# A change to a kernel

A Trainium2 kernel in raw Bass. Each change is traced through the code before it is run; then its result is given, and at the end why.

## The inputs

From the reference program:

~~~python
kernel_name = 'mk_cond_resid_d4_seqx_r8_704b70'
~~~

The reference program's inputs, by name, type and shape:

~~~text
x: float32 [8, 128, 512]
itok_B_0_7: int32 [8]
itok_B_0_2: int32 [8]
itok_Bx16_0_63: int32 [8, 16]
itok_B_207_1644: int32 [8]
itok_B_0_23: int32 [8]
L0_cond_W: float32 [512, 512]
L0_cond_Wr: float32 [8, 512]
L0_cond_A: float32 [8, 16, 512]
L0_cond_B: float32 [8, 512, 16]
L1_cond_W: float32 [512, 512]
L1_cond_lora_A: float32 [5, 512, 32]
L1_cond_lora_B_w: float32 [512, 32]
L2_cond_Wq: float32 [4096, 512]
L2_cond_Wk: float32 [1024, 512]
L2_cond_Wv: float32 [1024, 512]
L2_cond_Wo: float32 [512, 4096]
L2_cond_q_norm_w: float32 [128]
L2_cond_k_norm_w: float32 [128]
L2_cond_k_cache: float32 [64, 32, 8, 128]
L2_cond_v_cache: float32 [64, 32, 8, 128]
L3_cond_W: float32 [512, 512]
L3_cond_b: float32 [512]
L3_cond_lora_As: float32 [32, 512, 16]
L3_cond_lora_Bs: float32 [32, 16, 512]
~~~

## The kernel

This version passes the check below. Parts that the changes do not touch are left out, as marked.

~~~python
from contextlib import ExitStack
import numpy as np
import concourse.bass as bass
from concourse import mybir
FP32 = mybir.dt.float32
FP32R = mybir.dt.float32r
BF16 = mybir.dt.bfloat16
I32 = mybir.dt.int32
U32 = mybir.dt.uint32
ALU = mybir.AluOpType
ACT = mybir.ActivationFunctionType
B, T, DM = 8, 128, 512
P = 128
KC = DM // P
E, R0 = 8, 16
R1, R3 = 32, 16
HQ, HK, D = 32, 8, 128
REP = HQ // HK
PAGES, PSIZE, NPP = 64, 32, 16
L = NPP * PSIZE
NK = L + T
KT = NK // P
# ... lines 23 to 25 left out
LANG_BIAS, SCALING0, SCALING1, SCALING3 = 5.0, 2.0, 0.5, 2.0
MASKED = -1e30
WG = 5120
NPIECE = 8
WPIECE = WG // NPIECE
W_Q, W_KV, W_O = 0, KC * REP * D, KC * (REP * D + 2 * D)
W_BASE0, W_AR, W_BASE1, W_BASE3 = 0, KC * DM, W_O, W_O
# ... lines 33 to 37 left out
ROUND = float(1.5 * 2**23)
PI_BELOW = float(np.float32(3.1415925))
def ge(eng, sem, value):
    if isinstance(value, int) and value <= 0:
        return
    eng.wait_ge(sem, value)
def wait_apart(eng, sem, value, passed):
    eng.wait_ge(sem, value)
    if not isinstance(value, int):
        eng.sem_inc(passed, 1)
def matmul3(pe, out, lhs, rhs, start, stop):
    pe.matmul(out, lhs[0], rhs[0], start=start, stop=False)
    pe.matmul(out, lhs[0], rhs[1], start=False, stop=False)
    return pe.matmul(out, lhs[1], rhs[0], start=False, stop=stop)
def f32(ap):
    return ap.bitcast(FP32)
def build(nc, x, xT, W, a1, b1, a3, b3, bcat0, bias3, kv_cache, table, q_w, k_w, inv_freq, ids, out):
    ctx = ExitStack()
    with ctx:
        def sb(name, shape, dt=FP32):
            return ctx.enter_context(nc.sbuf_tensor(name, shape, dt))
        def sem(name):
            return ctx.enter_context(nc.semaphore(name))
        resid = sb("resid", [P, B, DM])
        xTr = sb("xTr", [P, B, KC, T])
        WH = sb("WH", [P, 2 * WG], FP32R)
        WL = sb("WL", [P, 2 * WG], FP32R)
        Wraw = sb("Wraw", [P, WPIECE])
        ident = sb("ident", [P, P])
# ... lines 67 to 73 stand in the diff
        neg_half = sb("neg_half", [P, 8])
        XH = sb("XH", [P, KC, T], FP32R)
        XL = sb("XL", [P, KC, T], FP32R)
        KV = sb("KV", [P, KT, 2 * D])
        VH = sb("VH", [P, KT, D], FP32R)
        VL = sb("VL", [P, KT, D], FP32R)
        KTH = sb("KTH", [P, NK], FP32R)
        KTL = sb("KTL", [P, NK], FP32R)
        QTH = sb("QTH", [P, REP * T], FP32R)
        QTL = sb("QTL", [P, REP * T], FP32R)
        rt1 = sb("rt1", [P, (REP + 1) * D])
        rt2 = sb("rt2", [P, (REP + 1) * D])
        roped = sb("roped", [P, (REP + 1) * D])
        knew = sb("knew", [P, D])
        S = sb("S", [P, REP, NK])
        PH = sb("PH", [P, 3, REP * T], FP32R)
        PL = sb("PL", [P, 3, REP * T], FP32R)
        OH = sb("OH", [P, REP * T], FP32R)
        OL = sb("OL", [P, REP * T], FP32R)
        squares = sb("squares", [P, (REP + 1) * D], BF16)
        ssq = sb("ssq", [P, REP + 1])
        var = sb("var", [P, REP + 1])
        rstd = sb("rstd", [P, REP + 1])
        mx = sb("mx", [P, REP])
        nbias = sb("nbias", [P, REP])
        rsum = sb("rsum", [P, REP])
        rinv = sb("rinv", [P, REP])
        SP = [ctx.enter_context(nc.psum_tensor(f"SP{i}", [P, 1024], FP32)) for i in range(2)]
        PP = [ctx.enter_context(nc.psum_tensor(f"PP{i}", [P, 512], FP32)) for i in range(2)]
        MA = ctx.enter_context(nc.psum_tensor("MA", [P, 512], FP32))
        MB = ctx.enter_context(nc.psum_tensor("MB", [P, 512], FP32))
        def wcol(piece):
            return ((piece + NPIECE) % (2 * NPIECE)) * WPIECE
        passed = sem("passed")
        def piece_col(i):
            return ((i + 2 * NPIECE) % (2 * NPIECE)) * WPIECE
        def split(eng, hi, lo, src, hi_done, count):
            eng.tensor_scalar(hi, src, 1.0, 1.0, ALU.mult, ALU.mult).then_inc(hi_done, 1)
            wait_apart(eng, hi_done, count, passed)
# ... lines 113 to 123 stand in the diff
    ang, turns, red = (v["S"][:, i, 0:B * D // 2].rearrange("p (b f) -> p b f", b=B) for i in range(3))
    cosv = v["S"][:, 3, 0:B * D // 2].rearrange("p (b f) -> p b f", b=B)
    sinv = v["rt2"][:, 0:B * D // 2].rearrange("p (b f) -> p b f", b=B)
    redc = v["roped"][:, 0:B * D // 2].rearrange("p (b f) -> p b f", b=B)
    keyno = v["rt1"][:, 0:L]
    invf = v["knew"][:, 0:D // 2]
# ... lines 130 to 139 stand in the diff
        @block.sync
        def _(sp):
            for q in range(P // PSIZE):
                sp.dma_start(pages_i[q * PSIZE:(q + 1) * PSIZE, :], v["table"][q, :].partition_broadcast(PSIZE))\
                    .then_inc(pages_in, 16)
            for i in range(NPIECE):
                if i:
                    sp.wait_ge(w_low, i)
                sp.dma_start(Wraw[:, :], v["W"][0, :, i * WPIECE:(i + 1) * WPIECE]).then_inc(w_loaded, 16)
            sp.wait_ge(w_loaded, 16 * NPIECE)
            sp.wait_ge(pages_in, 16 * P // PSIZE)
        @block.scalar
        def _(act):
            for dst, src in (
                (seqi, ids[n_ids:n_ids + B].partition_broadcast(P)),
                (invf, v["inv_freq"].partition_broadcast(P)),
                (qw, v["q_w"].partition_broadcast(P)),
                (kw, v["k_w"].partition_broadcast(P)),
# ... lines 158 to 164 stand in the diff
            act.activation(sinv, red, ACT.Sin).then_inc(sin_done, 1)
            act.wait_ge(step, 12)
            act.activation(cosv, redc, ACT.Sin).then_inc(cos_done, 1)
            act.wait_ge(loaded, 16 * 8)
        @block.gpsimd
        def _(pool):
            pool.iota(keyno, pattern=[[1, L]], base=0, channel_multiplier=0,
# ... lines 172 to 182 stand in the diff
                               pattern=[[-1, P]], channel_multiplier=1)
            pool.memset(neg_half[:, :], -0.5)
            pool.memset(mask[:, :], 0.0)
            for i in range(NPIECE):
# ... lines 187 to 192 stand in the diff
            def done(ins):
                count[0] += 1
                ins.then_inc(step, 1)
# ... lines 196 to 202 stand in the diff
                                   ALU.mult))
            done(dve.tensor_scalar(turns, ang, float(1 / TWO_PI), ROUND, ALU.mult, ALU.add))
            done(dve.tensor_scalar(turns, turns, ROUND, None, ALU.subtract))
            done(dve.scalar_tensor_tensor(out=red, in0=turns, scalar=-C1, in1=ang, op0=ALU.mult, op1=ALU.add))
            done(dve.scalar_tensor_tensor(out=ang, in0=turns, scalar=-C2, in1=red, op0=ALU.mult, op1=ALU.add))
            done(dve.scalar_tensor_tensor(out=red, in0=turns, scalar=-C3, in1=ang, op0=ALU.mult, op1=ALU.add))
            done(dve.tensor_scalar(redc, red, float(np.pi / 2), None, ALU.add))
            done(dve.tensor_scalar(turns, redc, PI_BELOW, -TWO_PI, ALU.is_gt, ALU.mult))
            done(dve.tensor_tensor(redc, redc, turns, ALU.add))
            done(dve.tensor_scalar(redc, redc, PI_BELOW, -PI_BELOW, ALU.min, ALU.max))
            dve.wait_ge(sin_done, 1)
            dve.wait_ge(cos_done, 1)
            full = [P, B, 2, D // 2]
            for n, (trig, w) in enumerate(((cosv, qw), (sinv, qw), (cosv, kw), (sinv, kw))):
                dve.tensor_tensor(tabs[:, :, n, :].rearrange("p b (a f) -> p b a f", a=2),
                                  trig.unsqueeze(2).broadcast_to(full),
                                  w.rearrange("p (a f) -> p a f", a=2).unsqueeze(1).broadcast_to(full), ALU.mult)
            dve.wait_ge(pages_in, 16 * P // PSIZE)
            done(dve.tensor_copy(pages, pages_i))
            done(dve.tensor_scalar(first_rows, pages, float(PSIZE), key_in_page[:, 0:1], ALU.mult, ALU.add))
# ... lines 223 to 228 stand in the diff
    resid, xTr, XH, XL, WH, WL, Wraw, ident = (v[k] for k in ("resid", "xTr", "XH", "XL", "WH", "WL", "Wraw", "ident"))
    SP, PP, MA, MB = v["SP"], v["PP"], v["MA"], v["MB"]
    NH = E * R0
    h_all = v["S"][:, :, :].rearrange("p a b -> p (a b)")[:, 0:B * NH].rearrange("p (b n) -> p b n", b=B)
    logits = v["rt1"][:, 0:B * E].rearrange("p (b e) -> p b e", b=B)
    small = v["rt2"]
    onehot, gates, g2, top, idf, enum = (
        small[:, 64 * i:64 * i + B * E].rearrange("p (b e) -> p b e", b=B) for i in range(6))
# ... lines 237 to 240 left out
    BH, BL = v["PH"][:, 0, :], v["PL"][:, 0, :]
    Braw = v["KV"][:, :, :].rearrange("p a b -> p (a b)")[:, 0:DM]
# ... lines 243 to 245 left out
    (x_high, x_split, w_loaded, w_high, w_low, base_done, read, loaded, b_high, b_split,
     enum_done, step, exp_done, gated, hT_done, hT_high, hT_split, lora_done, added) = (sem(f"l0_{n}") for n in names)
    n_ids = 2 * B
    w = WG
    with nc.Block() as block:
        @block.sync
        def _(sp):
            sp.dma_start(lang_i, v["ids"][n_ids + B:n_ids + 2 * B].partition_broadcast(P)).then_inc(loaded, 16)
            sp.dma_start(Braw, v["bcat0"]).then_inc(loaded, 16)
            for i in range(NPIECE):
                if i:
                    sp.wait_ge(w_low, i)
                sp.dma_start(Wraw[:, :], v["W"][1, :, i * WPIECE:(i + 1) * WPIECE]).then_inc(w_loaded, 16)
            sp.wait_ge(loaded, 32)
        @block.gpsimd
        def _(pool):
            pool.iota(enum, pattern=[[0, B], [1, E]], base=0, channel_multiplier=0,
                      allow_small_or_imprecise_dtypes=True).then_inc(enum_done, 1)
            wait_apart(pool, loaded, 32, v["passed"])
            v["split"](pool, BH, BL, Braw, b_high, 1).then_inc(b_split, 1)
            with pool.Fori(0, B) as b:
                wait_apart(pool, x_high, b + 1, v["passed"])
                v["low_part"](XL[:, :, :], XH[:, :, :], xTr[:, bass.ds(b, 1), :, :]).then_inc(x_split, 1)
                wait_apart(pool, w_high, b + 1, v["passed"])
                v["low_part"](WL[:, bass.ds(b * WPIECE, WPIECE)], WH[:, bass.ds(b * WPIECE, WPIECE)], Wraw[:, :])\
                    .then_inc(w_low, 1)
        @block.tensor
        def _(pe):
            with pe.Fori(0, B) as b:
                pe.wait_ge(x_split, b + 1)
                pe.wait_ge(read, 2 * b)
                for c in range(KC):
                    base = w + W_BASE0 + c * DM
# ... lines 279 to 284 left out
                last.then_inc(base_done, 1)
            pe.wait_ge(b_split, 1)
            with pe.Fori(0, B) as b:
                pe.wait_ge(gated, b + 1)
                pe.transpose(PP[0][:, 0:P], hg[:, :], ident[:, :]).then_inc(hT_done, 1)
                pe.wait_ge(hT_split, b + 1)
                pe.wait_ge(added, b)
                matmul3(pe, SP[0][:, 0:DM], (HH, HL), (BH, BL), True, True).then_inc(lora_done, 1)
        @block.scalar
        def _(act):
            with act.Fori(0, B) as b:
                act.wait_ge(base_done, b)
# ... lines 297 to 299 left out
                act.wait_ge(w_loaded, 16 * b + 16)
                act.activation(WH[:, bass.ds(b * WPIECE, WPIECE)], Wraw[:, :], ACT.Copy).then_inc(w_high, 1)
            act.wait_ge(step, 5)
            act.activation(ediff, diff, ACT.Exp).then_inc(exp_done, 1)
            with act.Fori(0, B) as b:
                act.wait_ge(hT_done, b + 1)
                act.activation(HH, PP[0][:, 0:P], ACT.Copy).then_inc(hT_high, 1)
        @block.vector
        def _(dve):
            with dve.Fori(0, B) as b:
                dve.wait_ge(base_done, b + 1)
                row = resid[:, bass.ds(b, 1), :].rearrange("p a d -> p (a d)")
                dve.tensor_tensor(row, SP[0][:, 0:DM], row, ALU.add).then_inc(read, 1)
# ... lines 313 to 317 left out
            dve.wait_ge(loaded, 32)
            dve.wait_ge(enum_done, 1)
            count = [0]
            def done(ins):
                count[0] += 1
                ins.then_inc(step, 1)
                dve.wait_ge(step, count[0])
# ... lines 325 to 347 left out
            with dve.Fori(0, B) as b:
                dve.wait_ge(hT_done, b)
                dve.tensor_tensor(hg[:, :].rearrange("p (e r) -> p e r", e=E),
                                  h_all[:, bass.ds(b, 1), :].rearrange("p a (e r) -> p (a e) r", e=E),
                                  gates[:, bass.ds(b, 1), :].rearrange("p a e -> p (a e)").unsqueeze(2)
                                  .broadcast_to([P, E, R0]), ALU.mult).then_inc(gated, 1)
                dve.wait_ge(hT_high, b + 1)
                dve.tensor_tensor(HL, PP[0][:, 0:P], f32(HH), ALU.subtract).then_inc(hT_split, 1)
# ... lines 356 to 477 stand in the diff
             "qT qT_high qT_split knT knT_high knT_split scores masked nbias exps rinv probs pT p_high p_split pv "
             "o_high o_split o_proj o_added").split()
    s = dict(zip(names, (sem(f"a_{n}") for n in names)))
    (rows_copied, kv_loaded, mask_loaded, w_loaded, w_high, w_split, x_high, x_split, v_high, v_split, q_proj, kv_proj,
     kT_done, kT_high, kT_split, q_stats, q_mults, q_roped, q_var, rstd_done, kv_read, k_mults, k_roped, k_var,
     k_ready, qT_done, qT_high, qT_split, knT_done, knT_high, knT_split, scored, masked, nbias_done, exp_done,
     rinv_done, probs, pT_done, p_high, p_split, pv_done, o_high, o_split, o_proj, o_added) = (s[n] for n in names)
    QW = REP * D
# ... lines 486 to 490 left out
    with nc.Block() as block:
        @block.sync
        def _(sp):
            def load_piece(i):
                p = i + NPIECE
                sp.dma_start(Wraw[:, :], W[bass.ds(p // NPIECE, 1), :, bass.ds((p % NPIECE) * WPIECE, WPIECE)]
                             .rearrange("g p n -> p (g n)")).then_inc(w_loaded, 16)
# ... lines 498 to 510 left out
        def _(pool):
            def split_x(j):
                wait_apart(pool, x_high, j + 1, v["passed"])
                v["low_part"](XL[:, :, :], XH[:, :, :], xTr[:, bass.ds(j % B, 1), :, :]).then_inc(x_split, 1)
            def gather(j):
                pool.tensor_copy(rows[:, :], key_rows[:, bass.ds(j * KCT, KCT)]).then_inc(rows_copied, 1)
                wait_apart(pool, rows_copied, j + 1, v["passed"])
# ... lines 518 to 521 left out
            def split_piece(i, count):
                wait_apart(pool, w_high, count, v["passed"])
                c = v["piece_col"](i)
                v["low_part"](WL[:, bass.ds(c, WPIECE)], WH[:, bass.ds(c, WPIECE)], Wraw[:, :]).then_inc(w_split, 1)
            def step(i, last=False):
                wait_apart(pool, v_high, i + 1, v["passed"])
                v["low_part"](VL[:, :, :], VH[:, :, :], KV[:, :, D:2 * D]).then_inc(v_split, 1)
                if not last:
                    wait_apart(pool, kT_done, i + 1, v["passed"])
                    wait_apart(pool, v_split, i + 1, v["passed"])
                    gather(i + 1)
                for h in range(REP):
                    wait_apart(pool, rinv_done, REP * i + h + 1, v["passed"])
                    pool.tensor_scalar(S[:, h, :], S[:, h, :], rinv[:, h:h + 1], 1.0, ALU.mult, ALU.mult)\
                        .then_inc(probs, 1)
                if not last:
                    split_piece(i + AHEAD, i + 2)
                    norms(i + 1)
                    split_x(i + 2)
            def norms(j):
                wait_apart(pool, q_var, j + 1, v["passed"])
                wait_apart(pool, k_var, j + 1, v["passed"])
# ... lines 544 to 549 stand in the diff
            step(0)
            with pool.Fori(1, N_IT - 1) as i:
                step(i)
            step(N_IT - 1, last=True)
        @block.scalar
        def _(act):
            def q_squares(j):
                act.wait_ge(q_mults, j + 1)
                for h in range(REP):
                    last = act.activation(squares[:, h * D:(h + 1) * D], MA[:, h * D:(h + 1) * D], ACT.Square,
                                          accum_out=ssq[:, h:h + 1])
                last.then_inc(q_stats, 1)
            def kv(j):
# ... lines 563 to 567 left out
            def kT(j):
                act.wait_ge(kT_done, j + 1)
                ge(act, scored, REP * j)
                act.activation(KTH[:, 0:L], MB[:, :], ACT.Copy).then_inc(kT_high, 1)
            def qT(j):
                act.wait_ge(qT_done, j + 1)
                act.activation(QTH[:, :], MB[:, :], ACT.Copy).then_inc(qT_high, 1)
            def knT(j):
                act.wait_ge(knT_done, j + 1)
                act.activation(KTH[:, L:NK], SP[0][:, 512:512 + T], ACT.Copy).then_inc(knT_high, 1)
            def v_split_high(i):
# ... lines 579 to 581 left out
                act.activation(VH[:, :, :], KV[:, :, D:2 * D], ACT.Copy).then_inc(v_high, 1)
            def w_split_high(i, count):
                act.wait_ge(w_loaded, 16 * count)
                act.activation(WH[:, bass.ds(v["piece_col"](i), WPIECE)], Wraw[:, :], ACT.Copy).then_inc(w_high, 1)
            def exp(i, h):
                act.wait_ge(nbias_done, REP * i + h + 1)
                act.activation(S[:, h, :], S[:, h, :], ACT.Exp, bias=nbias[:, h:h + 1], scale=rstd[:, h:h + 1],
                               accum_out=rsum[:, h:h + 1]).then_inc(exp_done, 1)
            def pT(i, t):
                act.wait_ge(pT_done, KT * i + t + 1)
                ge(act, pv_done, KT * i + max(t - 2, 0))
                act.activation(PH[:, t % 3, :], pT_banks[t], ACT.Copy).then_inc(p_high, 1)
            def o(i):
                act.wait_ge(pv_done, KT * i + KT)
                ge(act, o_proj, i)
                act.activation(OH[:, :], MA[:, :], ACT.Copy).then_inc(o_high, 1)
            def step(i, last=False):
                v_split_high(i)
                exp(i, 0)
                exp(i, 1)
                if not last:
                    w_split_high(i + AHEAD, i + 2)
                exp(i, 2)
                exp(i, 3)
                if not last:
                    q_squares(i + 1)
                    kv(i + 1)
                    kT(i + 1)
                for t in range(KT):
                    pT(i, t)
                    if t == 1 and not last:
                        qT(i + 1)
                if not last:
                    knT(i + 1)
                o(i)
# ... lines 617 to 627 left out
        def _(dve):
# ... lines 629 to 632 left out
            def rope_mults(j, at, n, src, table, read):
                wide = [P, n, D]
                x3 = src.rearrange("p (h d) -> p h d", h=n)
                for k, t in enumerate((rt1, rt2)):
                    last = dve.tensor_tensor(t[:, at:at + n * D].rearrange("p (h d) -> p h d", h=n), x3,
                                             tabs[:, bass.ds(j % B, 1), table + k, :].broadcast_to(wide), ALU.mult)
                last.then_inc(read, 1)
            def rope_sums(j, at, n, read, summed):
# ... lines 641 to 644 left out
                dve.tensor_tensor(o[:, :, H:D], a[:, :, H:D], b[:, :, 0:H], ALU.add).then_inc(summed, 1)
# ... lines 646 to 651 left out
            def q_variance(j):
                dve.wait_ge(q_stats, j + 1)
                dve.tensor_scalar(var[:, 0:REP], ssq[:, 0:REP], D * EPS, None, ALU.add).then_inc(q_var, 1)
# ... lines 655 to 700 left out
            def step(i, first=False, last=False):
                mask_max(i, 0)
                mask_max(i, 1)
                inverse(i, 0)
                mask_max(i, 2)
                inverse(i, 1)
                mask_max(i, 3)
                inverse(i, 2)
                if not last:
                    q_rope_mults(i + 1)
                inverse(i, 3)
                if not last:
                    q_rope_sums(i + 1)
                    q_variance(i + 1)
                if not first:
                    o_add(i - 1)
                if not last:
                    k_rope(i + 1)
                    kT(i + 1)
                pT(i, 0)
                pT(i, 1)
                if not last:
                    qT(i + 1)
                    k_norm(i + 1)
                pT(i, 2)
                pT(i, 3)
                pT(i, 4)
                if not last:
                    knT(i + 1)
                    x_split_high(i + 2)
                o(i)
# ... lines 732 to 747 left out
        def _(pe):
            def w_half(j):
                return ((j // B) % 2) * WG
            def weights(j, at, n):
                base = w_half(j) + at
# ... lines 753 to 783 left out
            def kn_transpose(j):
                pe.wait_ge(k_ready, j + 1)
                pe.wait_ge(kv_read, j + 1)
                pe.transpose(SP[0][:, 512:512 + T], knew[:, :], ident[:, :]).then_inc(knT_done, 1)
            def score(i, h):
# ... lines 789 to 798 left out
                matmul3(pe, SP[h % 2][:, L:NK], qs, (KTH[:, L:NK], KTL[:, L:NK]), True, True).then_inc(scored, 1)
# ... lines 800 to 823 left out
            def step(i, first=False, last=False):
                score(i, 0)
                score(i, 1)
                if not last:
                    q_project(i + 1, (0, 1))
                score(i, 2)
                score(i, 3)
                if not last:
                    q_project(i + 1, (2, 3))
                if not first:
                    o_project(i - 1)
                if not last:
                    kv_project(i + 1)
                    k_transpose(i + 1)
                p_transpose(i, 0)
                p_transpose(i, 1)
                p_transpose(i, 2)
                if not last:
                    q_transpose(i + 1)
                pv(i, 0, last)
                p_transpose(i, 3)
                pv(i, 1, last)
                p_transpose(i, 4)
                pv(i, 2, last)
                if not last:
                    kn_transpose(i + 1)
                pv(i, 3, last)
                pv(i, 4, last)
# ... lines 852 to 861 left out
def kernel(**inputs):
# ... lines 863 to 865 left out
    def chunks(w):
# ... lines 867 to 874 left out
    for g in range(HK):
        rows = slice(g * REP * D, (g + 1) * REP * D)
        kv = np.concatenate([a["L2_cond_Wk"][g * D:(g + 1) * D], a["L2_cond_Wv"][g * D:(g + 1) * D]], 0)
        W[g + 1, :, W_Q:W_KV] = chunks(a["L2_cond_Wq"][rows]).reshape(P, -1)
        W[g + 1, :, W_KV:W_O] = chunks(kv).reshape(P, -1)
        W[g + 1, :, W_O:] = a["L2_cond_Wo"][:, rows].T.reshape(REP, D, DM).transpose(1, 0, 2).reshape(P, -1)
    half_pow = (10000.0 ** (np.arange(0, D, 2) / D)).astype(f)
    arrays = {
# ... lines 883 to 892 stand in the diff
        .reshape(HK * PAGES * PSIZE, 2 * D),
        "table": np.ascontiguousarray(a["itok_Bx16_0_63"].reshape(B, KCT, P // PSIZE).transpose(2, 0, 1))
        .reshape(P // PSIZE, B * KCT),
        "q_w": np.ascontiguousarray(a["L2_cond_q_norm_w"]),
        "k_w": np.ascontiguousarray(a["L2_cond_k_norm_w"]),
        "inv_freq": f(1) / half_pow,
        "ids": np.concatenate([a["itok_B_0_2"], a["itok_B_0_23"],
                               a["itok_B_207_1644"], a["itok_B_0_7"]]),
# ... lines 901 to 908 left out
~~~

## The check

Each version is built for the chip and then run in the instruction-level simulator with its race detector on. The run must end, and the outputs must be finite and agree with the reference within bounds. A version can fail by a data race, a semaphore race, a deadlock, NaN or inf, wrong values, a read of memory that it has not written, or a refusal by the build. The simulator fills memory that was never written with NaN and refuses most reads of bytes that still belong to an earlier tile. The race detector takes semaphore waits and drains, with what follows from them, as order. Queue order serves between TensorE's matmuls and transposes, except in the row-tile case below; on another engine it does not order a compute instruction's write after an earlier compute instruction's read, whatever the distance. It also counts as data races, when nothing orders them, two engines on one PSUM bank and 32-partition quadrant, reads included; two matmuls from different row tiles of one tiling mode into one bank and quadrant; and two Pool instructions in which different Q7 cores both read or both write the same 16 partitions, the cores being counted from each operand's start partition. A wait on an engine's compute instruction covers its earlier compute instructions. Most reads of SBUF or PSUM bytes last written under another tensor's name are refused, padding included.

## Change 1, to the kernel above

~~~diff
--- before.py
+++ after.py
@@ -67,7 +67,10 @@
         tabs = sb("tabs", [P, B, 4, D])
         mask_all = sb("mask_all", [P, B, L], BF16)
         mask = sb("mask", [P, NK], BF16)
-        idrow = sb("idrow", [1, 2 * B], I32)
+        adapters = sb("adapters", [P, B * KC * R1])
+        adapter_rows = sb("adapter_rows", [P, 2 * B + 1], U32)
+        select = sb("select", [P, 2, B])
+        chosen = sb("chosen", [P, 2])
         key_rows = sb("key_rows", [P, N_IT * KCT], U32)
         rows = sb("rows", [P, KCT], U32)
         biasb = sb("biasb", [P, DM])
@@ -113,11 +116,12 @@
             return eng.tensor_tensor(lo, src, f32(hi), ALU.subtract)
         def low_part(lo, hi, src):
             return nc.gpsimd.tensor_tensor(lo, src, f32(hi), ALU.subtract)
+        adapters1_in, adapters3_in = sem("adapters1_in"), sem("adapters3_in")
         setup(nc, sem, locals())
         layer0(nc, sem, locals())
-        lora_layer(nc, sem, locals(), "l1", a1, R1, lambda b: b1, 0, SCALING1, (W_BASE1 + WG), None)
+        lora_layer(nc, sem, locals(), "l1", 0, R1, W_BASE1 + WG, adapters1_in, 16 * B, None)
         attention(nc, sem, locals())
-        lora_layer(nc, sem, locals(), "l3", a3, R3, lambda b: b3[b, :, :], B, SCALING3, W_BASE3, out)
+        lora_layer(nc, sem, locals(), "l3", 1, R3, W_BASE3, adapters3_in, 16 * (B + 1), out)
 def setup(nc, sem, v):
     ident, tabs, mask_all, mask, neg_half, WH, WL, Wraw = (
         v[k] for k in ("ident", "tabs", "mask_all", "mask", "neg_half", "WH", "WL", "Wraw"))
@@ -130,10 +134,14 @@
     qw, kw = v["rt1"][:, 512:640], v["KV"][:, 0, 0:D]
     seqi = v["KV"][:, 1, 0:B].bitcast(I32)
     seqf, pos, tokno, key_in_page = (v["KV"][:, 2, 16 * i:16 * i + B] for i in range(4))
+    adapter_i = v["KV"][:, 1, 32:32 + 2 * B].bitcast(I32)
+    adapter_f, picked = v["KV"][:, 1, 64:64 + 2 * B], v["KV"][:, 1, 96:96 + B]
+    slot, batch_in_4 = (v["KV"][:, 1, 112 + 16 * i:112 + 16 * i + n] for i, n in ((0, 2), (1, B)))
+    b_row, batch_no = v["KV"][:, 1, 144:145], v["KV"][:, 1, 160:160 + B]
     pages_i = v["KV"][:, 3, 0:B * KCT].bitcast(I32)
     pages, first_rows = (v["KV"][:, 4, 32 * i:32 * i + B * KCT] for i in range(2))
-    loaded, w_loaded, const, w_high, w_low, step, sin_done, cos_done, tok_in, pages_in = (
-        sem(f"setup_{n}") for n in ("loaded", "w_loaded", "const", "w_high", "w_low", "step", "sin", "cos", "tok", "pages"))
+    loaded, w_loaded, const, w_high, w_low, step, sin_done, cos_done, tok_in, pages_in, rows_found = (
+        sem(f"setup_{n}") for n in ("loaded", "w_loaded", "const", "w_high", "w_low", "step", "sin", "cos", "tok", "pages", "rows"))
     ids = v["ids"]
     n_ids = 2 * B
     with nc.Block() as block:
@@ -158,7 +166,7 @@
                 (v["xTr"][:, :, :, :], v["xT"]),
                 (v["resid"][:, :, :], v["x"].rearrange("b t d -> t b d")),
                 (v["biasb"][:, :], v["bias3"].partition_broadcast(P)),
-                (v["idrow"][:, :], ids[0:n_ids].rearrange("(a n) -> a n", a=1)),
+                (adapter_i, ids[0:n_ids].partition_broadcast(P)),
             ):
                 act.dma_start(dst, src).then_inc(loaded, 16)
             act.wait_ge(step, 8)
@@ -172,11 +180,15 @@
                       allow_small_or_imprecise_dtypes=True).then_inc(const, 1)
             pool.iota(tokno[:, 0:1], pattern=[[0, 1]], base=0, channel_multiplier=1,
                       allow_small_or_imprecise_dtypes=True).then_inc(const, 1)
+            pool.iota(batch_no, pattern=[[1, B]], base=0, channel_multiplier=0,
+                      allow_small_or_imprecise_dtypes=True).then_inc(const, 1)
+            pool.iota(batch_in_4, pattern=[[0, B * R1 // P], [1, P // R1]], base=0, channel_multiplier=0,
+                      allow_small_or_imprecise_dtypes=True).then_inc(const, 1)
             for q in range(P // PSIZE):
-                pool.wait_ge(const, 2 + q)
+                pool.wait_ge(const, 4 + q)
                 pool.iota(key_in_page[q * PSIZE:(q + 1) * PSIZE, 0:1], pattern=[[0, 1]], base=0, channel_multiplier=1,
                           allow_small_or_imprecise_dtypes=True).then_inc(const, 1)
-            pool.wait_ge(const, 2 + P // PSIZE)
+            pool.wait_ge(const, 4 + P // PSIZE)
             pool.memset(ident[:, :], 0.0).then_inc(tok_in, 1)
             wait_apart(pool, tok_in, 1, v["passed"])
             pool.affine_select(out=ident[:, :], in_=ident[:, :], compare_op=ALU.not_equal, fill=1.0, base=0,
@@ -187,6 +199,8 @@
                 wait_apart(pool, w_loaded, 16 * (i + 1), v["passed"])
                 c = v["wcol"](i)
                 v["split"](pool, WH[:, c:c + WPIECE], WL[:, c:c + WPIECE], Wraw[:, :], w_high, i + 1).then_inc(w_low, 1)
+            pool.wait_ge(rows_found, 1)
+            load_adapters(nc, v, 0, v["a1"], R1, v["adapters1_in"])
         @block.vector
         def _(dve):
             count = [0]
@@ -196,7 +210,7 @@
                 dve.wait_ge(step, count[0])
             half = [P, B, D // 2]
             dve.wait_ge(loaded, 16 * 8)
-            dve.wait_ge(const, 2 + P // PSIZE)
+            dve.wait_ge(const, 4 + P // PSIZE)
             done(dve.tensor_copy(seqf, seqi))
             done(dve.tensor_scalar(pos, seqf, tokno[:, 0:1], None, ALU.add))
             done(dve.tensor_tensor(ang, pos.unsqueeze(2).broadcast_to(half), invf.unsqueeze(1).broadcast_to(half),
@@ -223,6 +237,24 @@
             for g in range(HK):
                 dve.tensor_scalar(v["key_rows"][:, g * B * KCT:(g + 1) * B * KCT], first_rows,
                                   float(g * PAGES * PSIZE), None, ALU.add)
+            select = v["select"]
+            done(dve.tensor_copy(adapter_f, adapter_i))
+            for i, r in enumerate((R1, R3)):
+                dve.tensor_scalar(slot[:, i:i + 1], tokno[:, 0:1], 1.0 / r, -(r - 1) / (2 * r), ALU.mult, ALU.add)
+            done(dve.tensor_scalar(v["adapter_rows"][:, 0:2 * B], adapter_f, float(P), tokno[:, 0:1], ALU.mult, ALU.add))
+            done(dve.tensor_scalar(slot, slot, ROUND, None, ALU.add))
+            done(dve.tensor_scalar(slot, slot, ROUND, None, ALU.subtract))
+            done(dve.tensor_scalar(select[:, 1, :], batch_no, slot[:, 1:2], None, ALU.is_equal))
+            dve.tensor_tensor_reduce(out=picked, in0=select[:, 1, :], in1=adapter_f[:, B:2 * B], scale=1.0, scalar=0.0,
+                                     op0=ALU.mult, op1=ALU.add, accum_out=b_row).then_inc(step, 1)
+            count[0] += 1
+            dve.wait_ge(step, count[0])
+            done(dve.tensor_scalar(b_row, b_row, slot[:, 1:2], None, ALU.subtract))
+            done(dve.tensor_scalar(v["adapter_rows"][:, 2 * B:2 * B + 1], b_row, float(R3), tokno[:, 0:1],
+                                   ALU.mult, ALU.add))
+            done(dve.tensor_scalar(select[:, 1, :], select[:, 1, :], SCALING3, None, ALU.mult))
+            done(dve.tensor_scalar(select[:, 0, :], batch_in_4, slot[:, 0:1], SCALING1, ALU.is_equal, ALU.mult))
+            dve.sem_inc(rows_found, 1)
             for b in range(B):
                 dve.tensor_scalar(mask_all[:, b, :], keyno, seqf[:, b:b + 1], MASKED, ALU.is_ge, ALU.mult)
 def layer0(nc, sem, v):
@@ -356,122 +388,210 @@
                 dve.wait_ge(lora_done, b + 1)
                 row = resid[:, bass.ds(b, 1), :].rearrange("p a d -> p (a d)")
                 dve.tensor_tensor(row, SP[0][:, 0:DM], row, ALU.add).then_inc(added, 1)
-def lora_layer(nc, sem, v, name, a_rows, rank, b_of, id_at, scaling, wbase, out):
-    resid, xTr, XH, XL, WH, WL, ident = (v[k] for k in ("resid", "xTr", "XH", "XL", "WH", "WL", "ident"))
-    SP, PP, MA, MB = v["SP"], v["PP"], v["MA"], v["MB"]
+def load_adapters(nc, v, layer, a_rows, rank, loaded):
+    n = KC * rank
+    for b in range(B):
+        nc.gpsimd.indirect_dma_start(v["adapters"][:, b * n:(b + 1) * n], None, a_rows, bass.IndirectOffsetOnAxis(
+            ap=v["adapter_rows"][:, layer * B + b:layer * B + b + 1], axis=0)).then_inc(loaded, 16)
+    if layer:
+        nc.gpsimd.indirect_dma_start(v["adapters"][:, B * n:B * n + DM], None, v["b3"], bass.IndirectOffsetOnAxis(
+            ap=v["adapter_rows"][:, 2 * B:2 * B + 1], axis=0)).then_inc(loaded, 16)
+def over_batches(eng, body):
+    half = B // 2
+    body(0, 0, 0)
+    body(1, 1, half)
+    with eng.Fori(1, half - 1) as m:
+        body(2 * m, 0, m)
+        body(2 * m + 1, 1, m + half)
+    body(B - 2, 0, half - 1)
+    body(B - 1, 1, B - 1)
+def step_exists(k):
+    return not isinstance(k, int) or 0 <= k < B
+def lora_layer(nc, sem, v, name, layer, rank, wbase, loaded, n_loads, out):
+    resid, xTr, XH, XL, WH, WL, ident, chosen = (
+        v[k] for k in ("resid", "xTr", "XH", "XL", "WH", "WL", "ident", "chosen"))
+    SP, PP, MT = v["SP"], v["PP"], (v["MA"], v["MB"])
     kv = v["KV"][:, :, :].rearrange("p a b -> p (a b)")
-    Araw = kv[:, 0:KC * P].rearrange("p (c r) -> p c r", c=KC)
-    Braw = kv[:, KC * P:KC * P + DM]
-    AH, AL = (v[k][:, :].rearrange("p (c r) -> p c r", c=KC) for k in ("QTH", "QTL"))
+    S = v["S"]
+    select = v["select"][:, layer, :]
+    groups = B * rank // P
+    n = KC * rank
+    per = P // rank
+    Araw = [v["adapters"][:, g * KC * P:(g + 1) * KC * P].rearrange("p (b c r) -> p c b r", b=per, c=KC)
+            for g in range(groups)]
+    Braw = v["adapters"][:, B * n:B * n + DM] if layer else kv[:, 0:DM]
+    flat = lambda t: v[t][:, :, :].rearrange("p a b -> p (a b)")[:, 0:KC * P]
+    hi_lo = [(v["QTH"][:, :], v["QTL"][:, :]), (flat("VH"), flat("VL"))][0:groups]
+    A = [[t.rearrange("p (c r) -> p c r", c=KC) for t in pair] for pair in hi_lo]
+    A4 = [[t.rearrange("p (c b r) -> p c b r", c=KC, b=per) for t in pair] for pair in hi_lo]
     BH, BL = v["PH"][:, 0, :], v["PL"][:, 0, :]
-    xs, xo, y = v["S"][:, 0, 0:DM], v["S"][:, 1, 0:DM], v["S"][:, 2, 0:DM]
-    LH, LL = v["OH"][:, 0:T], v["OL"][:, 0:T]
-    names = ("zero", "loaded", "ab_high", "ab_split", "x_copied", "x_biased", "xT", "xT_high", "xT_split", "low",
-             "low_high", "low_split", "base", "y", "yT", "kept", "stored")
-    (zeroed, loaded, ab_high, ab_split, x_copied, x_biased, xT_done, xT_high, xT_split, low_done,
-     low_high, low_split, base_done, y_done, yT_done, kept, stored) = (sem(f"{name}_{n}") for n in names)
+    X = [[t[:, :, :].rearrange("p c t -> p (c t)") for t in (XH, XL)], [v[t][:, 0:DM] for t in ("KTH", "KTL")]]
+    xs = [S[:, u, 0:DM] for u in range(2)]
+    y = [S[:, 2 + u, 0:DM] for u in range(2)]
+    xo = [kv[:, u * DM:(u + 1) * DM] for u in range(2)]
+    low = [(v["OH"][:, u * T:(u + 1) * T], v["OL"][:, u * T:(u + 1) * T]) for u in range(2)]
+    names = ("ab_high", "ab_split", "x_copied", "x_biased", "xT", "xT_high", "xT_split", "low", "chosen",
+             "low_high", "low_split", "base", "y", "yT", "yT_kept", "y_kept", "stored0", "stored1", "b_loaded")
+    (ab_high, ab_split, x_copied, x_biased, xT_done, xT_high, xT_split, low_done, chosen_done,
+     low_high, low_split, base_done, y_done, yT_done, yT_kept, y_kept, stored0, stored1, b_loaded) = (sem(f"{name}_{m}") for m in names)
+    stored = stored0, stored1
     last_layer = out is not None
+    exists = step_exists
     def row(b):
         return resid[:, bass.ds(b, 1), :].rearrange("p a d -> p (a d)")
     with nc.Block() as block:
         @block.sync
         def _(sp):
-            sp.wait_ge(zeroed, 2)
-            with sp.Fori(0, B) as b:
-                wait_apart(sp, ab_split, 2 * b, v["passed"])
-                a = sp.value_load(v["idrow"][0:1, bass.ds(b + id_at, 1)], min_val=0, max_val=a_rows.shape[0] - 1)
-                sp.dma_start(Araw[:, :, 0:rank],
-                             a_rows[bass.ds(a, 1), :, :, :].rearrange("a p c r -> p (a c) r")).then_inc(loaded, 16)
-                if last_layer:
-                    src = v["b3"][bass.ds(a, 1), :, :].rearrange("a r n -> (a r) n")
-                else:
-                    src = v["b1"]
-                sp.dma_start(Braw[0:rank, :], src).then_inc(loaded, 16)
-                if last_layer:
-                    sp.wait_ge(y_done, b + 1)
-                    sp.dma_start(out[bass.ds(b, 1), :, :].rearrange("a t d -> (a t) d"), y).then_inc(stored, 16)
+            def step(k, u, b):
+                sp.wait_ge(y_done, k + 1)
+                sp.dma_start(out[bass.ds(b, 1), :, :].rearrange("a t d -> (a t) d"), y[u])\
+                    .then_inc(stored[u], 16)
             if last_layer:
-                sp.wait_ge(stored, 16 * B)
+                over_batches(sp, step)
+                for u in range(2):
+                    sp.wait_ge(stored[u], 16 * B // 2)
+            else:
+                for q in range(per):
+                    sp.dma_start(Braw[q * rank:(q + 1) * rank, :], v["b1"]).then_inc(b_loaded, 16)
         @block.gpsimd
         def _(pool):
-            pool.memset(Araw[:, :, :], 0.0).then_inc(zeroed, 1)
-            pool.memset(Braw, 0.0).then_inc(zeroed, 1)
-            with pool.Fori(0, B) as b:
-                wait_apart(pool, loaded, 32 * b + 32, v["passed"])
-                wait_apart(pool, base_done, b, v["passed"])
-                v["split"](pool, AH, AL, Araw[:, :, :], ab_high, 2 * b + 1).then_inc(ab_split, 1)
-                v["split"](pool, BH, BL, Braw, ab_high, 2 * b + 2).then_inc(ab_split, 1)
-                if not last_layer:
-                    wait_apart(pool, y_done, b + 1, v["passed"])
-                    pool.tensor_copy(row(b), y).then_inc(kept, 1)
+            def keep(k, u, b):
+                wait_apart(pool, y_done, k + 1, v["passed"])
+                pool.tensor_copy(row(b), y[u]).then_inc(y_kept, 1)
+            def add_bias(k, u, b):
+                if exists(k - 2):
+                    wait_apart(pool, y_done, k - 1, v["passed"])
+                pool.tensor_tensor(xo[u], row(b), v["biasb"][:, :], ALU.add).then_inc(x_biased, 1)
+            over_batches(pool, add_bias if last_layer else keep)
         @block.scalar
         def _(act):
-            with act.Fori(0, B) as b:
-                act.wait_ge(y_done, b)
-                act.wait_ge(xT_done, b)
-                act.activation(xs, row(b), ACT.Copy).then_inc(x_copied, 1)
-                act.wait_ge(xT_done, b + 1)
-                act.wait_ge(base_done, b)
-                act.activation(XH[:, :, :].rearrange("p c t -> p (c t)"), MA[:, :], ACT.Copy).then_inc(xT_high, 1)
-                act.wait_ge(low_done, b + 1)
-                act.activation(LH, MB[:, 0:T], ACT.Copy, scale=scaling).then_inc(low_high, 1)
-                if not last_layer:
-                    act.wait_ge(yT_done, b + 1)
-                    act.activation(xTr[:, bass.ds(b, 1), :, :].rearrange("p a c t -> p (a c t)"), PP[0][:, :],
-                                   ACT.Copy).then_inc(kept, 1)
+            def copy_x(k, u, b):
+                if exists(k - 2):
+                    ge(act, xT_done, k - 1)
+                    ge(act, y_done, k - 1)
+                act.activation(xs[u], row(b), ACT.Copy).then_inc(x_copied, 1)
+            def high_xT(k, u):
+                act.wait_ge(xT_done, k + 1)
+                ge(act, base_done, k - 1)
+                act.activation(X[u][0], MT[u][:, :], ACT.Copy).then_inc(xT_high, 1)
+            def high_low(k, u):
+                act.wait_ge(chosen_done, k + 1)
+                act.wait_ge(low_done, k + 1)
+                ge(act, base_done, k - 1)
+                act.activation(low[u][0], PP[u][:, 0:T], ACT.Copy, scale=chosen[:, u:u + 1]).then_inc(low_high, 1)
+            def keep_yT(k, u, b):
+                act.wait_ge(yT_done, k + 1)
+                act.activation(xTr[:, bass.ds(b, 1), :, :].rearrange("p a c t -> p (a c t)"), SP[u][:, DM:2 * DM],
+                               ACT.Copy).then_inc(yT_kept, 1)
+            def step(k, u, b):
+                high_low(k, u)
+                if exists(k + 1):
+                    high_xT(k + 1, 1 - u)
+                if not last_layer and exists(k - 1):
+                    keep_yT(k - 1, 1 - u, b + B // 2 - 1 if u == 0 else b - B // 2)
+                if exists(k + 2):
+                    copy_x(k + 2, u, b + 1)
+            copy_x(0, 0, 0)
+            copy_x(1, 1, B // 2)
+            act.wait_ge(loaded, n_loads)
+            for g in range(groups):
+                act.activation(A4[g][0], Araw[g], ACT.Copy).then_inc(ab_high, 1)
+            high_xT(0, 0)
+            if not last_layer:
+                act.wait_ge(b_loaded, 16 * per)
+            act.activation(BH, Braw, ACT.Copy).then_inc(ab_high, 1)
+            over_batches(act, step)
+            if not last_layer:
+                keep_yT(B - 1, 1, B - 1)
         @block.vector
         def _(dve):
-            with dve.Fori(0, B) as b:
+            def choose(k, u, b):
+                dve.tensor_copy(chosen[:, u:u + 1], select[:, bass.ds(b, 1)]).then_inc(chosen_done, 1)
+            def low_xT(k, u):
+                dve.wait_ge(xT_high, k + 1)
+                dve.tensor_tensor(X[u][1], MT[u][:, :], f32(X[u][0]), ALU.subtract).then_inc(xT_split, 1)
+            def low_low(k, u):
+                dve.wait_ge(low_high, k + 1)
+                dve.scalar_tensor_tensor(out=low[u][1], in0=PP[u][:, 0:T], scalar=chosen[:, u:u + 1], in1=f32(low[u][0]),
+                                         op0=ALU.mult, op1=ALU.subtract).then_inc(low_split, 1)
+            def add(k, u):
+                dve.wait_ge(base_done, k + 1)
                 if last_layer:
-                    ge(dve, y_done, b)
-                    dve.tensor_tensor(xo, row(b), v["biasb"][:, :], ALU.add).then_inc(x_biased, 1)
-                dve.wait_ge(xT_high, b + 1)
-                dve.tensor_tensor(XL[:, :, :].rearrange("p c t -> p (c t)"), MA[:, :],
-                                  f32(XH[:, :, :]).rearrange("p c t -> p (c t)"), ALU.subtract).then_inc(xT_split, 1)
-                dve.wait_ge(low_high, b + 1)
-                dve.scalar_tensor_tensor(out=LL, in0=MB[:, 0:T], scalar=scaling, in1=f32(LH), op0=ALU.mult,
-                                         op1=ALU.subtract).then_inc(low_split, 1)
-                dve.wait_ge(base_done, b + 1)
-                if last_layer:
-                    dve.wait_ge(x_biased, b + 1)
-                    dve.wait_ge(stored, 16 * b)
-                    dve.tensor_tensor(y, SP[0][:, 0:DM], xo, ALU.add).then_inc(y_done, 1)
+                    dve.wait_ge(x_biased, k + 1)
+                    ge(dve, stored[u], 16 * (k // 2))
                 else:
-                    dve.wait_ge(kept, 2 * b)
-                    dve.wait_ge(x_copied, b + 1)
-                    dve.tensor_tensor(y, SP[0][:, 0:DM], xs, ALU.add).then_inc(y_done, 1)
+                    ge(dve, y_kept, k - 1)
+                    ge(dve, yT_done, k - 1)
+                    dve.wait_ge(x_copied, k + 1)
+                dve.tensor_tensor(y[u], SP[u][:, 0:DM], xo[u] if last_layer else xs[u], ALU.add).then_inc(y_done, 1)
+            def step(k, u, b):
+                low_low(k, u)
+                if exists(k + 1):
+                    choose(k + 1, 1 - u, b + B // 2 if u == 0 else b - B // 2 + 1)
+                    low_xT(k + 1, 1 - u)
+                add(k, u)
+            choose(0, 0, 0)
+            for g in range(groups):
+                dve.wait_ge(ab_high, g + 1)
+                dve.tensor_tensor(A4[g][1], Araw[g], f32(A4[g][0]), ALU.subtract).then_inc(ab_split, 1)
+            low_xT(0, 0)
+            dve.wait_ge(ab_high, groups + 1)
+            dve.tensor_tensor(BL, Braw, f32(BH), ALU.subtract).then_inc(ab_split, 1)
+            over_batches(dve, step)
         @block.tensor
         def _(pe):
-            with pe.Fori(0, B) as b:
-                pe.wait_ge(x_copied, b + 1)
+            def transpose_x(k, u):
+                pe.wait_ge(x_copied, k + 1)
+                ge(pe, xT_split, k - 1)
                 for c in range(KC):
-                    last = pe.transpose(MA[:, c * T:(c + 1) * T], xs[:, c * P:(c + 1) * P], ident[:, :])
+                    last = pe.transpose(MT[u][:, c * T:(c + 1) * T], xs[u][:, c * P:(c + 1) * P], ident[:, :])
                 last.then_inc(xT_done, 1)
-                pe.wait_ge(xT_split, b + 1)
-                pe.wait_ge(ab_split, 2 * b + 2)
+            def transpose_y(k, u):
+                pe.wait_ge(y_done, k + 1)
+                ge(pe, yT_kept, k - 1)
                 for c in range(KC):
-                    last = matmul3(pe, MB[:, 0:T], (AH[:, c, :], AL[:, c, :]), (XH[:, c, :], XL[:, c, :]), c == 0,
-                                   c == KC - 1)
+                    last = pe.transpose(SP[u][:, DM + c * T:DM + (c + 1) * T], y[u][:, c * P:(c + 1) * P], ident[:, :])
+                last.then_inc(yT_done, 1)
+            def x_of(u, c):
+                return X[u][0][:, c * T:(c + 1) * T], X[u][1][:, c * T:(c + 1) * T]
+            def times_a(k, u):
+                pe.wait_ge(xT_split, k + 1)
+                ge(pe, low_split, k - 1)
+                if isinstance(k, int) and k == 0:
+                    pe.wait_ge(ab_split, groups)
+                for c in range(KC):
+                    last = matmul3(pe, PP[u][:, 0:T], [t[:, c, :] for t in A[u % groups]], x_of(u, c), c == 0, c == KC - 1)
                 last.then_inc(low_done, 1)
-                pe.wait_ge(y_done, b)
-                for c in range(KC):
+            def times_w(k, u, chunks):
+                if chunks[0] == 0:
+                    ge(pe, y_done, k - 1)
+                for c in chunks:
                     at = wbase + c * DM
-                    matmul3(pe, SP[0][:, 0:DM], (XH[:, c, :], XL[:, c, :]), (WH[:, at:at + DM], WL[:, at:at + DM]), c == 0,
-                            False)
-                pe.wait_ge(low_split, b + 1)
-                matmul3(pe, SP[0][:, 0:DM], (LH, LL), (BH, BL), False, True).then_inc(base_done, 1)
-                if not last_layer:
-                    pe.wait_ge(y_done, b + 1)
-                    pe.wait_ge(kept, 2 * b)
-                    for c in range(KC):
-                        last = pe.transpose(PP[0][:, c * T:(c + 1) * T], y[:, c * P:(c + 1) * P], ident[:, :])
-                    last.then_inc(yT_done, 1)
+                    matmul3(pe, SP[u][:, 0:DM], x_of(u, c), (WH[:, at:at + DM], WL[:, at:at + DM]), c == 0, False)
+            def times_b(k, u):
+                pe.wait_ge(low_split, k + 1)
+                if isinstance(k, int) and k == 0:
+                    pe.wait_ge(ab_split, groups + 1)
+                matmul3(pe, SP[u][:, 0:DM], low[u], (BH, BL), False, True).then_inc(base_done, 1)
+            def step(k, u, b):
+                times_a(k, u)
+                times_w(k, u, range(KC // 2))
+                if exists(k + 1):
+                    transpose_x(k + 1, 1 - u)
+                times_w(k, u, range(KC // 2, KC))
+                if not last_layer and exists(k - 1):
+                    transpose_y(k - 1, 1 - u)
+                times_b(k, u)
+            transpose_x(0, 0)
+            over_batches(pe, step)
+            if not last_layer:
+                transpose_y(B - 1, 1)
 def attention(nc, sem, v):
     (resid, xTr, XH, XL, WH, WL, Wraw, ident, tabs, mask_all, mask, KV, key_rows, rows, VH, VL, KTH, KTL, QTH, QTL, rt1, rt2,
-     roped, knew, S, PH, PL, OH, OL, squares, ssq, var, rstd, mx, nbias, rsum, rinv, SP, PP, MA, MB, idrow,
+     roped, knew, S, PH, PL, OH, OL, squares, ssq, var, rstd, mx, nbias, rsum, rinv, SP, PP, MA, MB,
      neg_half) = (v[k] for k in (
          "resid xTr XH XL WH WL Wraw ident tabs mask_all mask KV key_rows rows VH VL KTH KTL QTH QTL rt1 rt2 "
-         "roped knew S PH PL OH OL squares ssq var rstd mx nbias rsum rinv SP PP MA MB idrow neg_half").split())
+         "roped knew S PH PL OH OL squares ssq var rstd mx nbias rsum rinv SP PP MA MB neg_half").split())
     kv_cache, W = v["kv_cache"], v["W"]
     names = ("rows_copied kv_loaded mask_loaded w_loaded w_high w_split x_high x_split v_high v_split q_proj kv_proj "
              "kT kT_high kT_split q_stats q_mults q_roped q_var rstd_done kv_read k_mults k_roped k_var k_ready "
@@ -544,6 +664,7 @@
                 pool.tensor_tensor(rstd[:, :], var[:, :], neg_half[:, 0:REP + 1], ALU.pow).then_inc(rstd_done, 1)
             gather(0)
             split_x(0)
+            load_adapters(nc, v, 1, v["a3"], R3, v["adapters3_in"])
             split_piece(NPIECE, 1)
             norms(0)
             split_x(1)
@@ -883,10 +1004,10 @@
         "x": np.ascontiguousarray(a["x"]),
         "xT": np.ascontiguousarray(a["x"].reshape(B, T, KC, P).transpose(3, 0, 2, 1)),
         "W": W,
-        "a1": np.ascontiguousarray(a["L1_cond_lora_A"].reshape(-1, KC, P, R1).transpose(0, 2, 1, 3)),
+        "a1": np.ascontiguousarray(a["L1_cond_lora_A"].reshape(-1, KC, P, R1).transpose(0, 2, 1, 3)).reshape(-1, KC * R1),
         "b1": np.ascontiguousarray(a["L1_cond_lora_B_w"].T),
-        "a3": np.ascontiguousarray(a["L3_cond_lora_As"].reshape(-1, KC, P, R3).transpose(0, 2, 1, 3)),
-        "b3": np.ascontiguousarray(a["L3_cond_lora_Bs"]),
+        "a3": np.ascontiguousarray(a["L3_cond_lora_As"].reshape(-1, KC, P, R3).transpose(0, 2, 1, 3)).reshape(-1, KC * R3),
+        "b3": a["L3_cond_lora_Bs"].reshape(-1, DM),
         "bcat0": np.ascontiguousarray(a["L0_cond_B"].transpose(0, 2, 1).reshape(E * R0, DM)),
         "bias3": np.ascontiguousarray(a["L3_cond_b"]),
         "kv_cache": np.concatenate([a["L2_cond_k_cache"], a["L2_cond_v_cache"]], -1).transpose(2, 0, 1, 3)
~~~

### Trace

**Step 1. The diff, hunk by hunk.**
- Buffers: `idrow` leaves; `adapters` [P,1024], `adapter_rows` [P,17] U32, `select` [P,2,8] and `chosen` [P,2] arrive.
- Build: two semaphores, `adapters1_in` and `adapters3_in`; new `lora_layer` arguments.
- Setup: scratch in `KV[:,1,32:168]`; `rows_found`; `adapter_i` replaces `idrow` in the DMA list; two more iotas, so `const` counts move by two; eight indirect DMAs on Pool; DVE computes row numbers and selectors.
- `lora_layer`: rewritten as a two-deep pipeline over u=0,1, using MA/MB, PP[u], both banks of SP[u], QTH/QTL, VH/VL, KTH/KTL, OH/OL halves, S rows and KV.
- Attention: the `idrow` name goes; nine indirect DMAs are added.
- Host arrays: a1, a3 and b3 become row tables.

**Step 2. Space.** Large tensors in bytes per partition: resid and xTr 32768, WH/WL 81920, Wraw 2560, ident 512, tabs 16384, masks 9472, key_rows 1024, rows 16, biasb 2048, neg_half 32, XH/XL 4096, KV 5120, VH/VL 5120, KTH/KTL 5120, QTH/QTL 4096, rt1/rt2/roped 7680, knew 512, S 10240, PH/PL 12288, OH/OL 4096, squares 1280, statistics 124. That is 206508. The new ones add 4096+68+64+8, giving 210744. The Trainium skill's SBUF page gives about 208 KiB usable, 212992 bytes. About 2.2 KB remains, more than rounding of a few tiny tensors takes.

**Step 3. Setup counts.** The `loaded` list is seqi, invf, qw, kw, xTr, resid, biasb, adapter_i: eight, so 16*8 holds. Four iotas precede the loop; `pool.wait_ge(const, 4 + q)` for q=0..3 waits 4,5,6,7 and ends at 8. DVE waits 8. The scratch ranges 0:8, 32:48, 64:80, 96:104, 112:114, 128:136, 144:145 and 160:168 do not overlap. `batch_in_4` has 2*4=8 elements, 0,1,2,3,0,1,2,3. ACT's `step` waits 8 and 12 precede the additions.

**Step 4. Are the DVE values right and ordered?** `slot` is t/r-(r-1)/(2r), within half of t//r, and adding ROUND makes it t//r. The two unwaited slot writes precede a `done` on `adapter_rows`, whose wait covers them. Row numbers are id*128+p, matching the [A,P,KC,R] layout flattened to rows. For b3: b_row is the id for batch t//16; (id - t//16)*16 + t = id*16 + t%16, never negative. The `tensor_tensor_reduce` increments `step`, and the count is advanced by hand. `select[:,0,b]` is 0.5 where t//32 == b%4; `select[:,1,b]` is 2.0 where t//16 == b. `rows_found` is raised after the last `done` wait, so Pool's DMAs read finished offsets.

**Step 5. Indirect loads.** Layer 1: eight DMAs to columns b*128, all 1024 columns; 16*B=128 is the only wait. Layer 3: eight to b*64, one to 512:1024, and 144 is waited. Could the second set overwrite data still in use? It is issued in the attention block, after the l1 block; the kernel already depends on block ends to order reused KV. ACT waits for `loaded`, and DVE reads Araw only after `ab_high`. Closed.

**Step 6. Is the packed algebra right?** Araw[g] views (b c r) as c,b,r: three free dims, as many as the existing tabs products use. A[u%groups] in l1: even k has b=0..3, group 0; odd k has b=4..7, group 1. The product has partitions (b r), masked by `chosen`. l1's Braw holds b1 four times through 32-partition DMAs, awaited at 64; l3's row t is the proper b3 row. Unselected partitions are multiplied by zero on finite data.

**Step 7. Batch indices.** `over_batches`: k=0 (b 0), k=1 (b 4), m=1,2 give k=2..5 (b 1,5,2,6), k=6 (b 3), k=7 (b 7). `choose` from k=2,u=0,b=1 gives b=5; from k=3,b=5 gives 2. `keep_yT` at k=2 takes b=1+3=4, batch of k=1; at k=3, 5-4=1. `copy_x` takes b+1 for k+2. All agree.

**Step 8. PSUM.** Eight banks: SP two each, PP two, MA, MB. `transpose_x(k)` waits xT_split k-1, so DVE's read at k-2 is over. `times_a(k)` waits low_split k-1. `times_w(k)` waits y_done k-1. `transpose_y(k)` waits yT_kept k-1 and uses the second bank, so it does not meet `add` in the first. ACT and DVE reads of one bank are ordered by xT_high and low_high. Each open group has its own bank, so `first_mm` clears nobody else's bits.

**Step 9. SBUF reuse, same engine included.** Does `choose(k+1)` overwrite `chosen[:,1-u]` before DVE's own `low_low(k-1)` read it? `add(k-1)` waited base_done k, PE raised it after low_split k: ordered. ACT's read is covered by low_high. The read after write on DVE goes through chosen_done, ACT, low_high. X and low: ACT waits base_done k-1, which follows xT_split and low_split for k-2; DVE's lows follow through xT_high and low_high. xs: `copy_x` waits xT_done and y_done k-1. y: l1 waits y_kept and yT_done k-1; l3 waits `stored[u]` at 16*(k//2), exactly the earlier stores of that u. xo: Pool waits y_done k-1. resid: copy_x, then add, then keep, on the same row.

**Step 10. Can the pipeline stop?** k=0: copies 0 and 1, transpose 0, high, low; PE times_a(0), transpose_x(1), then times_b(0) on low_split 1; add(0); copy_x(2). k=1: times_a(1) needs xT_split 2, given in DVE step 0; transpose_x(2) needs x_copied 3, given after add(0); transpose_y(0) precedes times_b(1); ACT keep_yT(0) precedes copy_x(3), which needs add(1), which needs times_b(1) and low_low(1), both independent of copy_x(3). k=2: add needs y_kept 1 and yT_done 1, present. The end: transpose_y(7) waits y_done 8 and yT_kept 6, given by keep_yT(5); the final keep_yT(7) follows. l3 drops the y transposes and ends at stored 64 per slot. No cycle.

**Step 11. Operands and names.** Nineteen names, nineteen targets. ACT takes a per-partition scale pointer, as the Trainium skill's ScalarE page says and `exp` already uses. `scalar_tensor_tensor` has one PSUM input. In `lora_layer` Pool touches only SBUF, all from partition 0. VH's first 512 columns are written before they are read. How the builder judges a two-dim iota pattern on a flat output, and the existing gather's exact form, stand in lines left out or unknown.

**Step 12. Weighing.** No fault was found. The riskiest new access is the alternating `chosen` column, closed by `dve.wait_ge(base_done, k + 1)` and `dve.wait_ge(low_high, k + 1)`. What remains is builder rules on the iota and indirect DMA. The forecast is a pass.

Verdict before the run: it passes the check (chance of passing: 83 in 100).

### Result

The version passed the check.

## Why change 1 passed

A near version failed with a semaphore race:

~~~text
SemaphoreRace: DVE (I-2623) waits for semaphore $212 l3_stored >= 16, which can be met by SP (I-2405) (incremented it to 16) and also by SP (I-2407) (incremented it to 32): on hardware the wait may pass after either.
~~~

From that version to this one:

~~~diff
--- before.py
+++ after.py
@@ -432,7 +432,8 @@
     low = [(v["OH"][:, u * T:(u + 1) * T], v["OL"][:, u * T:(u + 1) * T]) for u in range(2)]
     names = ("ab_high", "ab_split", "x_copied", "x_biased", "xT", "xT_high", "xT_split", "low", "chosen",
-             "low_high", "low_split", "base", "y", "yT", "yT_kept", "y_kept", "stored", "b_loaded")
+             "low_high", "low_split", "base", "y", "yT", "yT_kept", "y_kept", "stored0", "stored1", "b_loaded")
     (ab_high, ab_split, x_copied, x_biased, xT_done, xT_high, xT_split, low_done, chosen_done,
-     low_high, low_split, base_done, y_done, yT_done, yT_kept, y_kept, stored, b_loaded) = (sem(f"{name}_{m}") for m in names)
+     low_high, low_split, base_done, y_done, yT_done, yT_kept, y_kept, stored0, stored1, b_loaded) = (sem(f"{name}_{m}") for m in names)
+    stored = stored0, stored1
     last_layer = out is not None
     exists = step_exists
@@ -444,8 +445,10 @@
             def step(k, u, b):
                 sp.wait_ge(y_done, k + 1)
-                sp.dma_start(out[bass.ds(b, 1), :, :].rearrange("a t d -> (a t) d"), y[u]).then_inc(stored, 16)
+                sp.dma_start(out[bass.ds(b, 1), :, :].rearrange("a t d -> (a t) d"), y[u])\
+                    .then_inc(stored[u], 16)
             if last_layer:
                 over_batches(sp, step)
-                sp.wait_ge(stored, 16 * B)
+                for u in range(2):
+                    sp.wait_ge(stored[u], 16 * B // 2)
             else:
                 for q in range(per):
@@ -516,5 +519,5 @@
                 if last_layer:
                     dve.wait_ge(x_biased, k + 1)
-                    ge(dve, stored, 16 * (k - 1))
+                    ge(dve, stored[u], 16 * (k // 2))
                 else:
                     ge(dve, y_kept, k - 1)
~~~

The near version broke at the layer-3 output stores. `y[u]` is reused two steps later, so `add` must know that the store of step k-2 has landed.

In the near version both slots' stores incremented one semaphore, and `add` waited `16 * (k - 1)`. At k=2 that is 16. SP gates each store only with `sp.wait_ge(y_done, k + 1)`, so the store of k=1 can be issued while that of k=0 is in flight. Either one can bring the count to 16, which is what the message reports: `l3_stored >= 16` can be met by SP I-2405 and also by I-2407. DVE could then overwrite `y[0]` while it is still being read out.

The passing version has `stored = stored0, stored1`, `.then_inc(stored[u], 16)` and `ge(dve, stored[u], 16 * (k // 2))`. At k=2 the wait is `stored0` at 16. Only the k=0 store can meet it, because k=2's store needs `y_done` 3, which that very `add` raises. So one store per semaphore is in flight at a time. This follows from the code; the Trainium skill's DMA page gives the same rule, one semaphore per in-flight slot.

The trace in hindsight. Step 9 decided it: "l3 waits `stored[u]` at 16*(k//2), exactly the earlier stores of that u". Recounted: 16 at k=2 and 3, 32 at k=4 and 5, 48 at k=6 and 7, and the last waits are 64 each, as step 10 says. It checked the count but did not say why one shared count would fail, and step 12 ranked `chosen` as riskiest instead. Step 12's "closed by `dve.wait_ge(base_done, k + 1)` and `dve.wait_ge(low_high, k + 1)`" is true of `chosen`, the access it names. Step 5 rested on the kernel's existing reliance on block ends, step 2 on a guess about rounding, and step 11 left the iota and indirect DMA forms open. The pass settles those for the build and simulator; a chip was not run.

To carry over. When a single-buffered output store becomes double-buffered, check whether two stores can be in flight on the semaphore that guards buffer reuse; if they can, give each slot its own semaphore and count only that slot's stores.
